# A change to a kernel

A Trainium2 kernel in Tile. Each change is traced through the code before it is run; then its result is given, and at the end why.

## The inputs

From the reference program:

~~~python
kernel_name = 'mk_flamingo_gated_d2_seqx_r8_8509d0'
~~~

The reference program's inputs, by name, type and shape:

~~~text
x: float32 [4, 512, 128]
ctx_1024: float32 [4, 77, 128]
itok_BxS_8_8191: int32 [4, 512]
itok_BxS2_1_8191: int32 [4, 77]
mask_BxSxS2_if1: int32 [4, 512, 77]
g_xattn: float32 [2]
g_ffn: float32 [2]
L0_xattn_Wq: float32 [128, 128]
L0_xattn_Wk: float32 [128, 128]
L0_xattn_Wv: float32 [128, 128]
L0_xattn_Wo: float32 [128, 128]
L0_xattn_bo: float32 [128]
L0_ffn_w_router: float32 [128, 8]
L0_ffn_w1: float32 [8, 128, 512]
L0_ffn_b1: float32 [8, 512]
L0_ffn_w2: float32 [8, 512, 128]
L0_ffn_b2: float32 [8, 128]
L1_xattn_W_q: float32 [128, 128]
L1_xattn_W_k: float32 [128, 128]
L1_xattn_W_v: float32 [128, 128]
L1_xattn_W_o: float32 [128, 128]
L1_ffn_gate_w: float32 [8, 128]
L1_ffn_w1: float32 [512, 8, 128]
L1_ffn_b1: float32 [8, 512]
L1_ffn_w2: float32 [128, 8, 512]
L1_ffn_b2: float32 [8, 128]
~~~

## The kernel

This version passes the check below.

~~~python
from contextlib import ExitStack
import concourse.bass as bass
import concourse.tile as tile
from concourse import mybir
from concourse._compat import with_exitstack
from concourse.masks import make_identity
F32 = mybir.dt.float32
I32 = mybir.dt.int32
BF16 = mybir.dt.bfloat16
AF = mybir.ActivationFunctionType
ALU = mybir.AluOpType
AX = mybir.AxisListType
P = 128
B, S, D = 4, 512, 128
KV = 77
H, HD = 16, 8
NT = S // P
E, F = 8, 512
NC = F // P
HB = 4
EPS = 1e-5
MASKED = -3e38
INV_SQRT_HD = 1.0 / (HD ** 0.5)
SLOPES = [(2.0 ** (-8.0 / H)) ** i for i in range(1, H + 1)]
CAP = B * S // 2
REGION = 2048
UNUSED = CAP
NFULL, NTAIL = 7, 9
MARKS = CAP // P
NBLK = NFULL + NTAIL
W2_AT, B1_AT, B2_AT = F, 2 * F, 2 * F + NC
WROW = 2 * F + NC + D
BIG = 1000.0
PAY = D + 2
SPARE = NFULL * 256 + NTAIL * P
@with_exitstack
def flamingo_kernel(ctx: ExitStack, tc: tile.TileContext, a: dict, out: bass.AP):
    nc = tc.nc
    PSUM = bass.MemoryType.PSUM
    ENG = mybir.EngineType
    const = ctx.enter_context(tc.tile_pool(name="const", bufs=1))
    wpool = ctx.enter_context(tc.tile_pool(name="weights", bufs=1))
    act = ctx.enter_context(tc.tile_pool(name="act", bufs=2))
    small = ctx.enter_context(tc.tile_pool(name="small", bufs=2))
    blk = ctx.enter_context(tc.tile_pool(name="blk", bufs=2))
    keep = ctx.enter_context(tc.tile_pool(name="keep", bufs=2))
    dram = ctx.enter_context(tc.tile_pool(name="dram", bufs=1, space=bass.MemoryType.DRAM))
    ps_mm = ctx.enter_context(tc.tile_pool(name="ps_mm", bufs=6, space=PSUM))
    ps_o = ctx.enter_context(tc.tile_pool(name="ps_o", bufs=1, space=PSUM))
    ctx.enter_context(tc.manual_schedule(engines={ENG.PE, ENG.Activation, ENG.DVE}))
    def bank():
        return ps_mm.tile([P, 512], F32, tag="mm", name="mm")
    def load(name, shape, src, dtype=F32, eng=None):
        t = wpool.tile(shape, dtype, tag=name, name=name)
        (eng or nc.sync).dma_start(out=t, in_=src)
        return t
    x_sb = [wpool.tile([P, NT, D], F32, tag=f"x{b}", name=f"x{b}") for b in range(B)]
    def load_x(b):
        nc.sync.dma_start(out=x_sb[b], in_=a["x"][b].rearrange("(t p) d -> p t d", p=P))
    load_x(0)
    ctxT = load("ctxT", [P, B * KV], a["ctxT"], eng=nc.scalar)
    W = [{}, {}]
    for l in range(2):
        W[l]["wk"] = load(f"wk{l}", [P, 2, D], a[f"wk{l}"], eng=nc.scalar)
        W[l]["wq"] = load(f"wq{l}", [P, 2, D], a[f"wq{l}"], eng=nc.scalar)
        if l == 0:
            wv = load("wv", [P, 2 * D], a["wv"], eng=nc.scalar)
            gates = wpool.tile([P, 4], F32, tag="gates", name="gates")
            nc.scalar.dma_start(out=gates[:, 0:2], in_=a["g_xattn"].partition_broadcast(P))
            nc.scalar.dma_start(out=gates[:, 2:4], in_=a["g_ffn"].partition_broadcast(P))
        W[l]["wo"] = load(f"wo{l}", [D, D], a[f"wo{l}"])
        W[l]["router"] = load(f"router{l}", [D, E], a[f"router{l}"])
        if l == 0:
            load_x(1)
            bo = wpool.tile([P, D], F32, tag="bo", name="bo")
            nc.sync.dma_start(out=bo, in_=a["bo"].partition_broadcast(P))
    load_x(2)
    load_x(3)
    qpos_i = load("qpos_i", [P, B * NT], a["qpos"], dtype=I32)
    kpos_i = wpool.tile([P, B * KV], I32, tag="kpos_i", name="kpos_i")
    nc.sync.dma_start(out=kpos_i, in_=a["kpos"].partition_broadcast(P))
    msk_i, mskT_i = [], []
    for b in range(B):
        msk_i.append(load(f"msk{b}", [P, NT, KV], a["mask"][b].rearrange("(t p) k -> p t k", p=P), dtype=I32))
        mskT_i.append(load(f"mskT{b}", [KV, S], a["maskT"][b], dtype=I32))
    ident = const.tile([P, P], F32, tag="ident", name="ident")
    make_identity(nc, ident)
    mhalf = const.tile([P, NT], F32, tag="mhalf", name="mhalf")
    nc.gpsimd.memset(mhalf, -0.5)
    def counted(name, shape, pattern, base=0, channel_multiplier=0, dtype=F32):
        t = const.tile(shape, dtype, tag=name, name=name)
        nc.gpsimd.iota(
            t, pattern=pattern, base=base, channel_multiplier=channel_multiplier,
            allow_small_or_imprecise_dtypes=True,
        )
        return t
    prow = counted("prow", [P, 1], [[0, 1]], channel_multiplier=1, dtype=I32)
    slot_i = const.tile([P, 2], I32, tag="slot_i", name="slot_i")
    nc.vector.tensor_scalar(slot_i[:, 0:1], prow, 15, None, ALU.bitwise_and)
    nc.vector.tensor_scalar(slot_i[:, 1:2], prow, 4, 1, ALU.arith_shift_right, ALU.bitwise_and)
    slot = const.tile([P, 2], F32, tag="slot", name="slot")
    nc.vector.tensor_copy(slot, slot_i)
    row_r = const.tile([P, 1], F32, tag="row_r", name="row_r")
    row_p = const.tile([P, 1], F32, tag="row_p", name="row_p")
    nc.vector.tensor_scalar(row_r, slot[:, 0:1], float(HD), None, ALU.is_equal)
    nc.vector.tensor_scalar(row_p, slot[:, 0:1], float(HD + 1), None, ALU.is_equal)
    base_slope = const.tile([P, 1], F32, tag="base_slope", name="base_slope")
    for g in range(HB):
        nc.vector.memset(base_slope[32 * g : 32 * g + 32, :], SLOPES[4 * g])
    k_scale, k_ones, k_slope = [], [], []
    for w in range(2):
        own = const.tile([P, 1], F32, tag=f"own{w}", name=f"own{w}")
        nc.vector.tensor_scalar(own, slot[:, 1:2], float(w), None, ALU.is_equal)
        t = const.tile([P, 1], F32, tag=f"k_scale{w}", name=f"k_scale{w}")
        nc.vector.tensor_scalar(t, own, INV_SQRT_HD, None, ALU.mult)
        k_scale.append(t)
        t = const.tile([P, 1], F32, tag=f"k_ones{w}", name=f"k_ones{w}")
        nc.vector.tensor_tensor(t, own, row_r, ALU.mult)
        k_ones.append(t)
        t = const.tile([P, 2], F32, tag=f"k_slope{w}", name=f"k_slope{w}")
        nc.vector.tensor_tensor(own, own, row_p, ALU.mult)
        nc.vector.tensor_tensor(own, own, base_slope, ALU.mult)
        for h in range(2):
            nc.vector.tensor_scalar(t[:, h : h + 1], own, SLOPES[2 * h + w] / SLOPES[0], None, ALU.mult)
        k_slope.append(t)
    ones_pat = const.tile([KV + 1, HB, 32], F32, tag="ones_pat", name="ones_pat")
    nc.vector.memset(ones_pat, 0.0)
    for j in range(HB):
        nc.vector.memset(ones_pat[:, j, j * HD : (j + 1) * HD], 1.0)
    eTs = []
    for i in range(8):
        t = const.tile([KV + 1, S], F32, tag=f"eT{i}", name=f"eT{i}")
        nc.gpsimd.memset(t[64 : KV + 1, :], 1.0)
        eTs.append(t)
    m_pads = []
    for i in range(2):
        t = const.tile([P, NT, 2, P], F32, tag=f"m_pad{i}", name=f"m_pad{i}")
        nc.gpsimd.memset(t, 0.0)
        m_pads.append(t)
    kbs = []
    for l in range(2):
        kbs.append(const.tile([P, 2, 2, B, KV], F32, tag=f"kb{l}", name=f"kb{l}"))
    def keys(l):
        for h in range(2):
            ps = bank()
            nc.tensor.matmul(ps[:, : B * KV], lhsT=W[l]["wk"][:, h, :], rhs=ctxT, start=True, stop=True)
            for w in range(2):
                kb = kbs[l][:, h, w].rearrange("p b k -> p (b k)")
                nc.scalar.activation(
                    kb, ps[:, : B * KV], AF.Identity, bias=k_ones[w][:, 0:1], scale=k_scale[w][:, 0:1]
                )
                if l == 1:
                    nc.vector.scalar_tensor_tensor(kb, kpos, k_slope[w][:, h : h + 1], kb, ALU.mult, ALU.add)
    vbs = [const.tile([KV, 2, HB, HB, 32], F32, tag=f"vb{b}", name=f"vb{b}") for b in range(B)]
    def values(b):
        vb = vbs[b]
        nc.gpsimd.memset(vb, 0.0)
        ps = bank()
        nc.tensor.matmul(ps[:KV, : 2 * D], lhsT=ctxT[:, b * KV : (b + 1) * KV], rhs=wv, start=True, stop=True)
        v = ps[:KV, : 2 * D].rearrange("k (lg j d) -> k lg j d", j=HB, d=HD)
        o = vb.rearrange("k l g j c -> k (l g) j c")
        for j in range(HB):
            nc.vector.tensor_copy(o[:, :, j, j * HD : (j + 1) * HD], v[:, :, j, :])
    class Norm:
        def __init__(self, b):
            self.x = x_sb[b]
        def stats(self):
            x = self.x
            mv = small.tile([P, NT, 2], F32, tag="mv", name="mv", bufs=3)
            for t in range(NT):
                st = small.tile([P, 6], F32, tag="st", name="st", bufs=3)
                nc.vector.bn_stats(st, x[:, t, :])
                nc.vector.bn_aggr(mv[:, t, :], st)
            self.rstd = small.tile([P, NT], F32, tag="rstd", name="rstd", bufs=3)
            nc.gpsimd.tensor_scalar(self.rstd, mv[:, :, 1], EPS, None, ALU.add)
            nc.gpsimd.tensor_tensor(self.rstd, self.rstd, mhalf, ALU.pow)
            self.mv = mv
        def shift(self):
            self.nmr = small.tile([P, NT], F32, tag="nmr", name="nmr", bufs=3)
            nc.vector.scalar_tensor_tensor(self.nmr, self.mv[:, :, 0], -1.0, self.rstd, ALU.mult, ALU.mult)
        def norm(self, xn):
            self.xn = xn
            for t in range(NT):
                nc.scalar.activation(
                    xn[:, t, :D], self.x[:, t, :], AF.Identity, bias=self.nmr[:, t : t + 1],
                    scale=self.rstd[:, t : t + 1],
                )
        def turned(self):
            self.ps = bank()
            for t in range(NT):
                nc.tensor.transpose(self.ps[:, t * P : (t + 1) * P], self.xn[:, t, :D], ident)
            self.xnT = act.tile([P, S], F32, tag="xnT", name="xnT", bufs=3)
            nc.scalar.copy(self.xnT, self.ps)
    class Attention:
        def __init__(self, l, b):
            self.l, self.b = l, b
            self.qa, self.eT, self.ps = {}, {}, None
        def stats(self):
            self.norm = Norm(self.b)
            self.norm.stats()
            if self.l == 1:
                b = self.b
                self.sq = small.tile([P, NT, 2, 8], F32, tag="sq", name="sq")
                nc.gpsimd.tensor_tensor(
                    self.sq.rearrange("p t a x -> p t (a x)"),
                    qpos[:, b * NT : (b + 1) * NT].unsqueeze(2).to_broadcast([P, NT, H]),
                    slopes.unsqueeze(1).to_broadcast([P, NT, H]),
                    ALU.mult,
                )
        def turn(self):
            self.norm.shift()
            self.norm.norm(act.tile([P, NT, D], F32, tag="xn", name="xn"))
            if self.l == 0:
                x = x_sb[self.b]
                nc.gpsimd.tensor_tensor(x, x, gbo.unsqueeze(1).to_broadcast([P, NT, D]), ALU.add)
        def turned(self):
            self.norm.turned()
        def query(self):
            self.q = []
            for h in range(2):
                ps = bank()
                nc.tensor.matmul(ps, lhsT=W[self.l]["wq"][:, h, :], rhs=self.norm.xnT, start=True, stop=True)
                q = act.tile([P, S], F32, tag=f"q{h}", name=f"q{h}")
                nc.scalar.activation(q, ps, AF.Identity, bias=row_p[:, 0:1])
                self.q.append(q)
            self.mx = small.tile([P, NT, 2, 8], F32, tag="mx", name="mx")
        def scores(self, t):
            l, b = self.l, self.b
            ps = [bank() for _ in range(HB)]
            view = [p[:, : 4 * KV].rearrange("p (a w k) -> p a w k", a=2, w=2) for p in ps]
            if l == 1:
                for g in range(HB):
                    nc.tensor.matmul(
                        ps[g][:, : 4 * KV],
                        lhsT=ident16,
                        rhs=msk[b][:, t, :].unsqueeze(1).to_broadcast([P, 4, KV]),
                        start=True,
                        stop=False,
                    )
            for h in range(2):
                for g in range(HB):
                    rows = slice(32 * g, 32 * g + 32)
                    nc.tensor.matmul(
                        view[g][:, h],
                        lhsT=self.q[h][rows, t * P : (t + 1) * P],
                        rhs=kbs[l][rows, h, :, b, :],
                        start=(l == 0),
                        stop=(l == 0 or h == 1),
                    )
            for g in range(HB):
                nc.vector.tensor_reduce(self.mx[:, t, :, 2 * g : 2 * g + 2], view[g], AX.X, ALU.max)
        def lower(self):
            pad = m_pads[(self.l * B + self.b) % 2]
            self.pad = pad
            to = pad.rearrange("p t a (x i) -> p (t a) x i", i=16)[:, :, :, HD]
            mx = self.mx.rearrange("p t a x -> p (t a) x")
            if self.l == 0:
                nc.vector.tensor_scalar(to, mx, -1.0, None, ALU.mult)
            else:
                sq = self.sq.rearrange("p t a x -> p (t a) x")
                nc.vector.tensor_tensor(mx, mx, sq, ALU.subtract)
                nc.vector.scalar_tensor_tensor(to, mx, -1.0, sq, ALU.mult, ALU.subtract)
        def lowered(self):
            for h in range(2):
                ps = bank()
                for t in range(NT):
                    nc.tensor.transpose(ps[:, t * P : (t + 1) * P], self.pad[:, t, h, :], ident)
                qa = act.tile([P, S], F32, tag=f"qa{h}", name=f"qa{h}")
                nc.vector.tensor_tensor(qa, ps, self.q[h], ALU.add)
                self.qa[h] = qa
        def exps(self, j):
            l, b, h, w = self.l, self.b, j // 2, j % 2
            ps = [bank() for _ in range(HB)]
            if l == 1:
                for g in range(HB):
                    nc.tensor.matmul(ps[g][:KV, :], lhsT=ident16[:KV, :KV], rhs=mskT[b], start=True, stop=False)
            for g in range(HB):
                rows = slice(32 * g, 32 * g + 32)
                nc.tensor.matmul(
                    ps[g][:KV, :], lhsT=kbs[l][rows, h, w, b, :], rhs=self.qa[h][rows, :],
                    start=(l == 0), stop=True,
                )
            self.eT[j] = [eTs[4 * (j % 2) + g] for g in range(HB)]
            for g in range(HB):
                nc.scalar.activation(self.eT[j][g][:KV, :], ps[g][:KV, :], AF.Exp)
        def sums(self, j):
            if j == 0:
                self.o = ps_o.tile([P, S], F32, tag="o", name="o")
            for g in range(HB):
                nc.tensor.matmul(
                    self.o[g * 32 : (g + 1) * 32, :], lhsT=vbs[self.b][:, self.l, g, j, :],
                    rhs=self.eT[j][g][:KV, :], start=(j == 0), stop=(j == HB - 1),
                )
        def dens(self, j):
            n = KV + self.l
            if j == 0:
                self.den = ps_o.tile([P, S], F32, tag="den", name="den")
            for g in range(HB):
                nc.tensor.matmul(
                    self.den[g * 32 : (g + 1) * 32, :], lhsT=ones_pat[:n, j, :],
                    rhs=self.eT[j][g][:n, :], start=(j == 0), stop=(j == HB - 1),
                )
        def den_out(self):
            self.den_sb = act.tile([P, S], F32, tag="den_sb", name="den_sb", bufs=1)
            nc.scalar.copy(self.den_sb, self.den)
            self.oT = act.tile([P, S], F32, tag="oT", name="oT", bufs=1)
            nc.scalar.copy(self.oT, self.o)
        def invert(self):
            ps = bank()
            for t in range(NT):
                ts = slice(t * P, (t + 1) * P)
                nc.tensor.transpose(ps[:, ts], self.den_sb[:, ts], ident)
            rden = small.tile([P, NT, H], F32, tag="rden", name="rden")
            nc.vector.reciprocal(rden, ps.rearrange("p (t h d) -> p t h d", t=NT, d=HD)[:, :, :, 0])
            self.rden = act.tile([P, NT * H, HD], F32, tag="rdens", name="rdens", bufs=1)
            nc.scalar.copy(self.rden, rden.rearrange("p t h -> p (t h)").unsqueeze(2).to_broadcast([P, NT * H, HD]))
        def ratio(self):
            ps = bank()
            for t in range(NT):
                ts = slice(t * P, (t + 1) * P)
                nc.tensor.transpose(ps[:, ts], self.rden[:, t * H : (t + 1) * H, :].rearrange("p h d -> p (h d)"), ident)
            nc.vector.tensor_tensor(self.oT, self.oT, ps, ALU.mult)
        def finish(self):
            x = x_sb[self.b]
            ps = bank()
            for t in range(NT):
                ts = slice(t * P, (t + 1) * P)
                nc.tensor.matmul(ps[:, ts], lhsT=self.oT[:, ts], rhs=W[self.l]["wo"], start=True, stop=True)
            xf = x.rearrange("p t d -> p (t d)")
            nc.vector.scalar_tensor_tensor(xf, ps, gates[:, self.l : self.l + 1], xf, ALU.mult, ALU.add)
    class Routing:
        def __init__(self, l, group):
            self.l, self.group = l, group
            self.carry = None
            self.scatters = []
        def stats(self, b):
            self.b = b
            self.norm = Norm(b)
            self.norm.stats()
        def turn(self):
            self.norm.shift()
            self.rows = act.tile([P, 2, NT, PAY], F32, tag="rows", name="rows", bufs=3)
            self.norm.norm(self.rows[:, 0])
            nc.gpsimd.tensor_copy(self.rows[:, 1, :, :D], self.rows[:, 0, :, :D])
            nc.gpsimd.tensor_copy(self.rows[:, :, :, D + 1], pair_at[:, self.b % 2])
        def turned(self):
            self.norm.turned()
        def logits(self):
            ps = bank()
            lg = ps[:, : NT * E].rearrange("p (t e) -> p t e", e=E)
            for t in range(NT):
                nc.tensor.matmul(
                    lg[:, t, :], lhsT=self.norm.xnT[:, t * P : (t + 1) * P], rhs=W[self.l]["router"],
                    start=True, stop=True,
                )
            p = self.sm("prob")
            r1 = self.sm("r1", (P, NT))
            nc.vector.tensor_reduce(r1, lg, AX.X, ALU.max)
            nc.vector.tensor_tensor(p, lg, self.wide(r1), ALU.subtract)
            nc.scalar.activation(p, p, AF.Exp)
            self.p = p
        def sm(self, name, shape=(P, NT, E)):
            return small.tile(list(shape), F32, tag=name, name=name, bufs=2)
        def wide(self, v):
            return v.unsqueeze(2).to_broadcast([P, NT, E])
        def choose(self):
            sm, wide, p = self.sm, self.wide, self.p
            rank_b = rank.unsqueeze(1).to_broadcast([P, NT, E])
            r2 = sm("r2", (P, NT))
            nc.vector.tensor_reduce(r2, p, AX.X, ALU.add)
            nc.vector.reciprocal(r2, r2)
            nc.vector.tensor_tensor(p, p, wide(r2), ALU.mult)
            gw = sm("gw", (P, 2, NT))
            pick = sm("pick", (P, 2, NT, E))
            self.pick = pick
            def first(q, n):
                m = gw[:, n, :]
                nc.vector.tensor_reduce(m, q, AX.X, ALU.max)
                s = sm(f"s{n}")
                nc.vector.tensor_tensor(s, q, wide(m), ALU.is_equal)
                nc.vector.tensor_tensor(s, s, rank_b, ALU.mult)
                c = sm(f"c{n}", (P, NT))
                nc.vector.tensor_reduce(c, s, AX.X, ALU.max)
                nc.vector.tensor_tensor(pick[:, n], s, wide(c), ALU.is_equal)
            first(p, 0)
            q = sm("q")
            nc.vector.scalar_tensor_tensor(q, pick[:, 0], -2.0, p, ALU.mult, ALU.add)
            first(q, 1)
            nc.vector.tensor_scalar(
                self.rows[:, :, :, D], gw, gates[:, 2 + self.l : 3 + self.l], None, ALU.mult
            )
        def count(self):
            sm, pick = self.sm, self.pick
            m = sm("m")
            nc.vector.tensor_tensor(m, pick[:, 0], pick[:, 1], ALU.add)
            before = sm("before", (P, NT + 1, E))
            if self.carry is None:
                nc.vector.memset(before[:, 0, :], 0.0)
            else:
                nc.vector.tensor_copy(before[:, 0, :], self.carry)
            for t in range(NT):
                nc.vector.tensor_tensor(before[:, t + 1, :], before[:, t, :], m[:, t, :], ALU.add)
            self.carry = before[:, NT, :]
            self.ps = bank()
            place = self.ps[:, : NT * E]
            nc.tensor.matmul(place, lhsT=upper, rhs=m.rearrange("p t e -> p (t e)"), start=True, stop=False)
            nc.tensor.matmul(
                place, lhsT=ones, rhs=before[:, :NT, :].rearrange("p t e -> p (t e)"), start=False, stop=True
            )
        def send(self):
            pl = self.sm("pl")
            nc.vector.tensor_tensor(
                pl, self.ps[:, : NT * E].rearrange("p (t e) -> p t e", e=E),
                region.unsqueeze(1).to_broadcast([P, NT, E]), ALU.add,
            )
            v = self.sm("v", (P, 2, NT, E))
            nc.vector.tensor_tensor(v, self.pick, pl.unsqueeze(1).to_broadcast([P, 2, NT, E]), ALU.mult)
            f = self.sm("f", (P, 2, NT))
            nc.vector.tensor_reduce(f, v, AX.X, ALU.add)
            to = small.tile([P, 2, NT], I32, tag="rows_to", name="rows_to", bufs=3)
            nc.vector.tensor_copy(to, f)
            self.left = [(self.rows, to, t, k) for t in range(NT) for k in range(2)]
        def scatter(self, n=2):
            for rows, to, t, k in self.left[:n]:
                i = nc.gpsimd.indirect_dma_start(
                    out=xgs[self.l][self.group][:, :],
                    out_offset=bass.IndirectOffsetOnAxis(ap=to[:, k, t : t + 1], axis=0),
                    in_=rows[:, k, t, :],
                    in_offset=None,
                )
                for other in self.scatters:
                    tc.declare_no_dep(i.ins, other.ins, reason="each pair has a row of its own")
                self.scatters.append(i)
            self.left = self.left[n:]
        def table(self):
            def sm(name, shape):
                return small.tile(list(shape), F32, tag=name, name=name, bufs=1)
            ps = bank()
            n = ps[:, :E]
            nc.tensor.matmul(n, lhsT=ones, rhs=self.carry, start=True, stop=True)
            over = sm("over", (P, E, MARKS))
            nc.vector.tensor_tensor(
                over, n.unsqueeze(2).to_broadcast([P, E, MARKS]), mark.unsqueeze(1).to_broadcast([P, E, MARKS]),
                ALU.is_gt,
            )
            o4 = over.rearrange("p e (i two) -> p e i two", two=2)
            ft = sm("ft", (P, 2, E))
            nc.vector.tensor_reduce(ft[:, 0, :], o4[:, :, :, 1], AX.X, ALU.add)
            nc.vector.tensor_reduce(ft[:, 1, :], o4[:, :, :, 0], AX.X, ALU.add)
            nc.vector.tensor_tensor(ft[:, 1, :], ft[:, 1, :], ft[:, 0, :], ALU.subtract)
            low = sm("low", (P, 2, E, E))
            for k in range(2):
                nc.vector.tensor_tensor(
                    low[:, k], ft[:, k, :].unsqueeze(1).to_broadcast([P, E, E]), below, ALU.mult
                )
            first = sm("first", (P, 2, E))
            nc.vector.tensor_reduce(first, low, AX.X, ALU.add)
            at = sm("at", (P, E, MARKS // 2))
            nc.vector.tensor_scalar(at, o4[:, :, :, 1], -BIG, BIG, ALU.mult, ALU.add)
            nc.vector.tensor_tensor(at, at, first[:, 0, :].unsqueeze(2).to_broadcast([P, E, MARKS // 2]), ALU.add)
            nc.vector.tensor_tensor(at, at, nth, ALU.add)
            hit = sm("hit", (P, (MARKS // 2 + 1) * E))
            nc.vector.scalar_tensor_tensor(
                hit[:, : MARKS // 2 * E], at.rearrange("p e i -> p (e i)"), full_no, full_row, ALU.is_equal, ALU.mult
            )
            tail = sm("tail", (P, E))
            nc.vector.tensor_scalar(tail, ft[:, 1, :], -BIG, BIG + NBLK - 1, ALU.mult, ALU.add)
            nc.vector.tensor_tensor(tail, tail, first[:, 1, :], ALU.subtract)
            row = sm("row", (P, E))
            nc.vector.scalar_tensor_tensor(row, ft[:, 0, :], 256.0, row_of[:, :, 0], ALU.mult, ALU.add)
            nc.vector.scalar_tensor_tensor(hit[:, MARKS // 2 * E :], tail, block_no, row, ALU.is_equal, ALU.mult)
            begin = sm("begin", (P, 1))
            nc.vector.tensor_reduce(begin, hit, AX.X, ALU.add)
            ps = bank()
            nc.tensor.transpose(ps[:1, :P], begin, ident)
            begins = small.tile([1, NBLK], I32, tag="begins", name="begins", bufs=1)
            nc.vector.tensor_scalar(begins, ps[:1, :NBLK], float(UNUSED), None, ALU.add)
            _, self.begins = nc.values_load_multi_w_load_instructions(
                begins, engines=(ENG.SP,), min_val=0, max_val=(E - 1) * REGION + CAP - P,
                skip_runtime_bounds_check_because="it is a block's first row, from a table of such rows",
            )
    class Blocks:
        def __init__(self, routing):
            self.r, self.l, self.group = routing, routing.l, routing.group
            self.w, self.x, self.xT, self.h = {}, {}, {}, {}
            self.scatters = []
        def size(self, i):
            return 2 if i < NFULL else 1
        def at(self, i):
            return 256 * i if i < NFULL else 256 * NFULL + P * (i - NFULL)
        def load_w(self, i):
            if i >= NBLK:
                return
            w = blk.tile([P, WROW], F32, tag="w", name="w", bufs=5)
            e = nc.s_assert_within(
                self.r.begins[i] >> 11, 0, E - 1,
                skip_runtime_bounds_check_because="a row lies in the region of an expert",
            )
            nc.sync.dma_start(out=w, in_=a[f"experts{self.l}"][bass.ds(e * P, P), :])
            self.w[i] = w
        def load_x(self, i):
            if i >= NBLK:
                return
            n = self.size(i)
            x = blk.tile([P, 2, PAY], F32, tag="xb", name="xb", bufs=6)
            nc.sync.dma_start(
                out=x[:, :n, :],
                in_=xgs[self.l][self.group][bass.ds(self.r.begins[i], n * P), :].rearrange("(s p) d -> p s d", p=P),
            )
            self.x[i] = x
        def turn(self, i):
            if i >= NBLK:
                return
            n, x = self.size(i), self.x[i]
            ps = bank()
            for s in range(n):
                nc.tensor.transpose(ps[:, s * P : (s + 1) * P], x[:, s, :D], ident)
            xT = blk.tile([P, 2 * P], F32, tag="xbT", name="xbT", bufs=2)
            nc.vector.tensor_copy(xT[:, : n * P], ps[:, : n * P])
            self.xT[i] = xT
        def up(self, i):
            if i >= NBLK:
                return
            n, w, xT = self.size(i) * P, self.w[i], self.xT.pop(i)
            h = blk.tile([P, NC, 2 * P], F32, tag="h", name="h", bufs=2)
            self.h[i] = h
            for half in range(2):
                ps = bank()
                for g in range(2):
                    c = 2 * half + g
                    nc.tensor.matmul(
                        ps[:, g * 256 : g * 256 + n], lhsT=w[:, c * P : (c + 1) * P], rhs=xT[:, :n],
                        start=True, stop=True,
                    )
                for g in range(2):
                    c = 2 * half + g
                    nc.scalar.activation(
                        h[:, c, :n], ps[:, g * 256 : g * 256 + n], AF.Gelu_apprx_tanh, bias=w[:, B1_AT + c : B1_AT + c + 1]
                    )
        def down(self, i):
            n, w, h, x = self.size(i), self.w.pop(i), self.h.pop(i), self.x.pop(i)
            y = bank()
            for s in range(n):
                for c in range(NC):
                    nc.tensor.matmul(
                        y[:, s * P : (s + 1) * P],
                        lhsT=h[:, c, s * P : (s + 1) * P],
                        rhs=w[:, W2_AT + c * P : W2_AT + (c + 1) * P],
                        start=(c == 0),
                        stop=(c == NC - 1),
                    )
            yb = blk.tile([P, 2, D], F32, tag="yb", name="yb", bufs=4)
            nc.vector.tensor_tensor(
                yb[:, :n, :],
                y[:, : n * P].rearrange("p (s d) -> p s d", s=n),
                w[:, B2_AT:].unsqueeze(1).to_broadcast([P, n, D]),
                ALU.add,
            )
            nc.vector.tensor_tensor(
                yb[:, :n, :], yb[:, :n, :], x[:, :n, D : D + 1].to_broadcast([P, n, D]), ALU.mult
            )
            to = blk.tile([P, 2], I32, tag="to", name="to", bufs=4)
            nc.vector.tensor_tensor(to[:, :n], x[:, :n, D + 1], spare[:, self.at(i) // P : self.at(i) // P + n], ALU.max)
            for s in range(n):
                k = nc.gpsimd.indirect_dma_start(
                    out=yks[self.l][self.group][:, :],
                    out_offset=bass.IndirectOffsetOnAxis(ap=to[:, s : s + 1], axis=0),
                    in_=yb[:, s, :],
                    in_offset=None,
                )
                for other in self.scatters:
                    tc.declare_no_dep(k.ins, other.ins, reason="each pair has a row of its own")
                self.scatters.append(k)
        def begin(self):
            for i in range(3):
                self.load_w(i)
            for i in range(4):
                self.load_x(i)
            self.turn(0)
            self.up(0)
            self.turn(1)
        def run(self, others):
            others = list(others)
            def other():
                if others:
                    others.pop(0)()
            for i in range(NBLK):
                self.load_w(i + 3)
                self.load_x(i + 4)
                self.up(i + 1)
                other()
                self.turn(i + 2)
                self.down(i)
                other()
            while others:
                other()
    def combine(l, b):
        x = x_sb[b]
        y = act.tile([P, 2, NT, D], F32, tag="y", name="y")
        for k in range(2):
            at = SPARE + k * CAP + b % 2 * S
            nc.sync.dma_start(out=y[:, k], in_=yks[l][b // 2][at : at + S, :].rearrange("(t p) d -> p t d", p=P))
        for k in range(2):
            nc.vector.tensor_tensor(x, x, y[:, k], ALU.add)
        if l == 1:
            nc.sync.dma_start(out=out[b].rearrange("(t p) d -> p t d", p=P), in_=x)
    at = [[Attention(l, b) for b in range(B)] for l in range(2)]
    at[0][0].stats()
    nc.scalar.activation(gates, gates, AF.Tanh)
    gbo = const.tile([P, D], F32, tag="gbo", name="gbo")
    nc.vector.tensor_scalar(gbo, bo, gates[:, 0:1], None, ALU.mult)
    keys(0)
    at[0][0].turn()
    at[0][0].turned()
    at[0][0].query()
    values(0)
    rank = const.tile([P, E], F32, tag="rank", name="rank")
    region = const.tile([P, E], F32, tag="region", name="region")
    below = const.tile([P, E, E], F32, tag="below", name="below")
    nc.gpsimd.memset(below, 0.0)
    for e in range(E):
        nc.gpsimd.memset(rank[:, e : e + 1], float(E - e))
        nc.gpsimd.memset(region[:, e : e + 1], float(REGION * e))
        if e:
            nc.gpsimd.memset(below[:, e, :e], 1.0)
    ones = const.tile([P, P], F32, tag="ones", name="ones")
    nc.gpsimd.memset(ones, 1.0)
    upper = const.tile([P, P], F32, tag="upper", name="upper")
    nc.gpsimd.affine_select(
        upper, ones, pattern=[[1, P]], compare_op=ALU.is_gt, fill=0.0, base=0, channel_multiplier=-1
    )
    mark = counted("mark", [P, MARKS], [[P, MARKS]])
    nth = counted("nth", [P, E, MARKS // 2], [[0, E], [1, MARKS // 2]])
    block_no = counted("block_no", [P, 1], [[0, 1]], channel_multiplier=1)
    row_of = counted("row_of", [P, E, MARKS // 2], [[REGION, E], [256, MARKS // 2]], base=-UNUSED)
    pair_at = counted(
        "pair_at", [P, 2, 2, NT], [[S, 2], [CAP, 2], [P, NT]], base=SPARE, channel_multiplier=1
    )
    spare = counted("spare", [P, SPARE // P], [[P, SPARE // P]], channel_multiplier=1)
    fill = const.tile([P, 2, CAP // P * PAY], F32, tag="fill", name="fill")
    nc.gpsimd.memset(fill, 0.0)
    xgs, yks = [], []
    for l in range(2):
        xgs.append([dram.tile([E * REGION, PAY], F32, tag=f"xg{l}{g}", name=f"xg{l}{g}") for g in range(2)])
        yks.append([dram.tile([SPARE + 2 * CAP, D], F32, tag=f"yk{l}{g}", name=f"yk{l}{g}") for g in range(2)])
    def clear(l, g):
        xg = xgs[l][g]
        for e in range(0, E, 2):
            nc.sync.dma_start(
                out=xg[e * REGION : (e + 2) * REGION, :].rearrange("(r q) d -> r (q d)", r=2)[:, : CAP * PAY].rearrange(
                    "r (p f) -> p r f", p=P
                ),
                in_=fill,
            )
        nc.sync.dma_start(
            out=xg[UNUSED : UNUSED + 256, :].rearrange("(p r) d -> p (r d)", p=P),
            in_=fill.rearrange("p r f -> p (r f)")[:, : 2 * PAY],
        )
    clear(0, 0)
    clear(0, 1)
    def block_table():
        odd_i = const.tile([P, 1], I32, tag="odd_i", name="odd_i")
        nc.gpsimd.iota(odd_i, pattern=[[0, 1]], base=NFULL, channel_multiplier=1)
        nc.vector.tensor_scalar(odd_i, odd_i, 1, None, ALU.bitwise_and)
        second = const.tile([P, 1], F32, tag="second", name="second")
        nc.vector.tensor_copy(second, odd_i)
        half_no = const.tile([P, 1], F32, tag="half_no", name="half_no")
        nc.vector.tensor_tensor(half_no, block_no, second, ALU.add)
        nc.vector.tensor_scalar(half_no, half_no, -0.5, 0.5 * NFULL, ALU.mult, ALU.add)
        late = const.tile([P, 1], F32, tag="late", name="late")
        nc.vector.tensor_scalar(late, block_no, float(NFULL), None, ALU.is_ge)
        full_no = const.tile([P, 1], F32, tag="full_no", name="full_no")
        nc.vector.tensor_tensor(full_no, half_no, late, ALU.mult)
        nc.vector.tensor_tensor(full_no, full_no, block_no, ALU.add)
        nc.vector.tensor_tensor(second, second, late, ALU.mult)
        nc.vector.tensor_scalar(second, second, float(P), None, ALU.mult)
        full_row = const.tile([P, E * MARKS // 2], F32, tag="full_row", name="full_row")
        nc.vector.tensor_scalar(full_row, row_of.rearrange("p e i -> p (e i)"), second, None, ALU.add)
        return full_no, full_row
    def second_layer():
        qpos = const.tile([P, B * NT], F32, tag="qpos", name="qpos")
        nc.gpsimd.tensor_copy(qpos, qpos_i)
        kpos = const.tile([P, B * KV], F32, tag="kpos", name="kpos")
        nc.gpsimd.tensor_copy(kpos, kpos_i)
        slopes = const.tile([P, H], F32, tag="slopes", name="slopes")
        for g in range(HB):
            for h in range(2):
                for w in range(2):
                    i = 8 * h + 2 * g + w
                    nc.gpsimd.memset(slopes[:, i : i + 1], SLOPES[4 * g + 2 * h + w])
        ident16 = const.tile([P, P], BF16, tag="ident16", name="ident16")
        nc.gpsimd.tensor_copy(ident16, ident)
        return qpos, kpos, slopes, ident16
    msk, mskT = [], []
    def mask(b):
        m = const.tile([P, NT, KV], BF16, tag=f"mb{b}", name=f"mb{b}")
        nc.gpsimd.tensor_scalar(m, msk_i[b], 0.0, MASKED, ALU.is_equal, ALU.mult)
        mT = const.tile([KV, S], BF16, tag=f"mbT{b}", name=f"mbT{b}")
        nc.gpsimd.tensor_scalar(mT, mskT_i[b], 0.0, MASKED, ALU.is_equal, ALU.mult)
        msk.append(m)
        mskT.append(mT)
    def first_scores(l):
        A = at[l]
        def stats(b):
            if l == 1:
                combine(0, b)
            A[b].stats()
        def pair(*f):
            return lambda: [g() for g in f]
        head = [lambda: stats(0), A[0].turn, A[0].turned, A[0].query] if l else []
        return head + [
            lambda: A[0].scores(0),
            lambda: (A[0].scores(1), stats(1)),
            lambda: (A[0].scores(2), A[1].turn()),
            lambda: (A[0].scores(3), A[1].turned()),
            lambda: (A[0].lower(), A[1].query()),
            A[0].lowered,
        ]
    for f in first_scores(0):
        f()
    for l in range(2):
        A = at[l]
        routings = [Routing(l, g) for g in range(2)]
        for b in range(B):
            more, rest, past = b + 1 < B, b + 2 < B, b > 0
            R = routings[(b - 1) // 2] if past else None
            late = routings[(b - 2) // 2] if b > 1 else None
            A[b].exps(0)
            if past:
                A[b - 1].invert()
            if more:
                A[b + 1].scores(0)
            if past:
                A[b - 1].ratio()
            if late:
                late.choose()
            A[b].exps(1)
            if past:
                A[b - 1].finish()
            A[b].sums(0)
            if more:
                A[b + 1].scores(1)
            A[b].dens(0)
            if past:
                R.stats(b - 1)
            if late:
                late.count()
                late.send()
                late.scatter(2)
            if l == 0:
                if more:
                    values(b + 1)
                mask(b)
            A[b].exps(2)
            if rest:
                if l == 1:
                    combine(0, b + 2)
                A[b + 2].stats()
            if past:
                R.turn()
            A[b].sums(1)
            if more:
                A[b + 1].scores(2)
            A[b].dens(1)
            if late:
                late.scatter(2)
                if b == 3:
                    late.table()
            A[b].exps(3)
            if past:
                R.turned()
            if rest:
                A[b + 2].turn()
            A[b].sums(2)
            if more:
                A[b + 1].scores(3)
            A[b].dens(2)
            if past:
                R.logits()
            if rest:
                A[b + 2].turned()
            if more:
                A[b + 1].lower()
            if late:
                late.scatter(2)
            A[b].sums(3)
            A[b].dens(3)
            A[b].den_out()
            if more:
                A[b + 1].lowered()
            if rest:
                A[b + 2].query()
            if late:
                late.scatter(2)
            if l == 0 and b == 0:
                full_no, full_row = block_table()
                qpos, kpos, slopes, ident16 = second_layer()
                clear(1, 0)
                clear(1, 1)
            if l == 0 and b == 1:
                keys(1)
        R = routings[1]
        blocks = [Blocks(r) for r in routings]
        blocks[0].begin()
        b = B - 1
        blocks[0].run([
            A[b].invert,
            A[b].ratio,
            A[b].finish,
            lambda: (R.choose(), R.count()),
            lambda: R.stats(b),
            lambda: (R.send(), R.scatter(8)),
            R.turn,
            R.turned,
            R.logits,
            R.choose,
            R.count,
            lambda: (R.table(), R.send(), R.scatter(8)),
        ])
        blocks[1].begin()
        blocks[1].run(first_scores(1) if l == 0 else [lambda: None] * 20 + [lambda: combine(1, 0), lambda: combine(1, 1)])
    for b in range(2, B):
        combine(1, b)
_OUT = ((B, S, D), "float32")
def _laid_out(i):
    import numpy as np
    def c(v):
        return np.ascontiguousarray(v)
    i = {k: np.asarray(v) for k, v in i.items()}
    a = {
        "x": c(i["x"]),
        "ctxT": c(i["ctx_1024"].reshape(B * KV, D).T),
        "qpos": c(i["itok_BxS_8_8191"].reshape(B * NT, P).T),
        "kpos": c(i["itok_BxS2_1_8191"].reshape(B * KV)),
        "mask": c(i["mask_BxSxS2_if1"]),
        "maskT": c(i["mask_BxSxS2_if1"].transpose(0, 2, 1)),
        "g_xattn": c(i["g_xattn"]),
        "g_ffn": c(i["g_ffn"]),
        "bo": c(i["L0_xattn_bo"]),
        "router0": c(i["L0_ffn_w_router"]),
        "router1": c(i["L1_ffn_gate_w"].T),
    }
    v = []
    for l, names in enumerate((("Wq", "Wk", "Wv", "Wo"), ("W_q", "W_k", "W_v", "W_o"))):
        q, k, w, o = (i[f"L{l}_xattn_{m}"].T for m in names)
        for n, m in (("wq", q), ("wk", k)):
            wide = np.zeros((D, 2, HB, 2, 16), np.float32)
            wide[..., :HD] = m.reshape(D, HB, 2, 2, HD).transpose(0, 2, 1, 3, 4)
            a[f"{n}{l}"] = wide.reshape(D, 2, D)
        a[f"wo{l}"] = c(o)
        v.append(w)
    a["wv"] = c(np.concatenate(v, 1))
    w1 = (i["L0_ffn_w1"], i["L1_ffn_w1"].transpose(1, 2, 0))
    w2 = (i["L0_ffn_w2"], i["L1_ffn_w2"].transpose(1, 2, 0))
    for l in range(2):
        rows = np.empty((E, P, WROW), np.float32)
        rows[:, :, :W2_AT] = w1[l]
        rows[:, :, W2_AT:B1_AT] = w2[l].reshape(E, NC, P, D).transpose(0, 2, 1, 3).reshape(E, P, NC * D)
        rows[:, :, B1_AT:B2_AT] = i[f"L{l}_ffn_b1"].reshape(E, NC, P).transpose(0, 2, 1)
        rows[:, :, B2_AT:] = i[f"L{l}_ffn_b2"][:, None, :]
        a[f"experts{l}"] = rows.reshape(E * P, WROW)
    return a
def kernel(**inputs):
    import concourse.bacc as bacc
    from concourse.bass_utils import run_bass_kernel_spmd
    nc = bacc.Bacc("TRN2", target_bir_lowering=False, num_devices=1)
    arrays, args = {}, {}
    for name, v in _laid_out(inputs).items():
        arrays[f"in_{name}"] = v
        args[name] = nc.dram_tensor(f"in_{name}", v.shape, mybir.dt.from_np(v.dtype), kind="ExternalInput").ap()
    out = nc.dram_tensor("out_0", _OUT[0], F32, kind="ExternalOutput").ap()
    with tile.TileContext(nc) as tc:
        flamingo_kernel(tc, args, out)
    r = run_bass_kernel_spmd(nc, [arrays], core_ids=[0])
    return r.results[0]["out_0"]
~~~

## The check

Each version is built for the chip and then run in the instruction-level simulator with its race detector on. The run must end, and the outputs must be finite and agree with the reference within bounds. A version can fail by a data race, a semaphore race, a deadlock, NaN or inf, wrong values, a read of memory that it has not written, or a refusal by the build. The simulator fills memory that was never written with NaN and refuses most reads of bytes that still belong to an earlier tile. Tile gives a tile its slot at its first write; tiles of one tag take their slots in the order in which the code first writes them, while other ready work may be reordered; a deadlock over slots is found when the kernel is built.

## Change 1, to the kernel above

~~~diff
--- before.py
+++ after.py
@@ -353,42 +353,43 @@
                     lg[:, t, :], lhsT=self.norm.xnT[:, t * P : (t + 1) * P], rhs=W[self.l]["router"],
                     start=True, stop=True,
                 )
-            p = self.sm("prob")
+            self.d = self.sm("d")
             r1 = self.sm("r1", (P, NT))
             nc.vector.tensor_reduce(r1, lg, AX.X, ALU.max)
-            nc.vector.tensor_tensor(p, lg, self.wide(r1), ALU.subtract)
-            nc.scalar.activation(p, p, AF.Exp)
-            self.p = p
+            nc.vector.tensor_tensor(self.d, lg, self.wide(r1), ALU.subtract)
+            self.p = self.sm("p")
+            nc.scalar.activation(self.p, self.d, AF.Exp)
         def sm(self, name, shape=(P, NT, E)):
             return small.tile(list(shape), F32, tag=name, name=name, bufs=2)
         def wide(self, v):
             return v.unsqueeze(2).to_broadcast([P, NT, E])
+        def first(self, q, n):
+            s, c = self.sm(f"s{n}"), self.sm(f"c{n}", (P, NT))
+            nc.vector.scalar_tensor_tensor(
+                s, q, 0.0, rank.unsqueeze(1).to_broadcast([P, NT, E]), ALU.is_ge, ALU.mult
+            )
+            nc.vector.tensor_reduce(c, s, AX.X, ALU.max)
+            nc.vector.tensor_tensor(self.pick[:, n], s, self.wide(c), ALU.is_equal)
         def choose(self):
-            sm, wide, p = self.sm, self.wide, self.p
-            rank_b = rank.unsqueeze(1).to_broadcast([P, NT, E])
+            sm = self.sm
+            self.pick = sm("pick", (P, 2, NT, E))
+            self.first(self.d, 0)
+            q, self.m1 = sm("q"), sm("m1", (P, NT))
+            nc.vector.scalar_tensor_tensor(q, self.pick[:, 0], MASKED, self.d, ALU.mult, ALU.add)
+            nc.vector.tensor_reduce(self.m1, q, AX.X, ALU.max)
+            self.e1 = sm("e1", (P, NT))
+            nc.scalar.activation(self.e1, self.m1, AF.Exp)
+            self.q = q
+        def choose_second(self):
+            sm, q, self.chosen = self.sm, self.q, self.rows
+            nc.vector.tensor_tensor(q, q, self.wide(self.m1), ALU.subtract)
+            self.first(q, 1)
             r2 = sm("r2", (P, NT))
-            nc.vector.tensor_reduce(r2, p, AX.X, ALU.add)
+            nc.vector.tensor_reduce(r2, self.p, AX.X, ALU.add)
             nc.vector.reciprocal(r2, r2)
-            nc.vector.tensor_tensor(p, p, wide(r2), ALU.mult)
-            gw = sm("gw", (P, 2, NT))
-            pick = sm("pick", (P, 2, NT, E))
-            self.pick = pick
-            def first(q, n):
-                m = gw[:, n, :]
-                nc.vector.tensor_reduce(m, q, AX.X, ALU.max)
-                s = sm(f"s{n}")
-                nc.vector.tensor_tensor(s, q, wide(m), ALU.is_equal)
-                nc.vector.tensor_tensor(s, s, rank_b, ALU.mult)
-                c = sm(f"c{n}", (P, NT))
-                nc.vector.tensor_reduce(c, s, AX.X, ALU.max)
-                nc.vector.tensor_tensor(pick[:, n], s, wide(c), ALU.is_equal)
-            first(p, 0)
-            q = sm("q")
-            nc.vector.scalar_tensor_tensor(q, pick[:, 0], -2.0, p, ALU.mult, ALU.add)
-            first(q, 1)
-            nc.vector.tensor_scalar(
-                self.rows[:, :, :, D], gw, gates[:, 2 + self.l : 3 + self.l], None, ALU.mult
-            )
+            gate = gates[:, 2 + self.l : 3 + self.l]
+            nc.vector.tensor_scalar(self.rows[:, 0, :, D], r2, gate, None, ALU.mult)
+            nc.vector.scalar_tensor_tensor(self.rows[:, 1, :, D], self.e1, gate, r2, ALU.mult, ALU.mult)
         def count(self):
             sm, pick = self.sm, self.pick
             m = sm("m")
@@ -415,11 +416,10 @@
             )
             v = self.sm("v", (P, 2, NT, E))
             nc.vector.tensor_tensor(v, self.pick, pl.unsqueeze(1).to_broadcast([P, 2, NT, E]), ALU.mult)
-            f = self.sm("f", (P, 2, NT))
-            nc.vector.tensor_reduce(f, v, AX.X, ALU.add)
             to = small.tile([P, 2, NT], I32, tag="rows_to", name="rows_to", bufs=3)
-            nc.vector.tensor_copy(to, f)
-            self.left = [(self.rows, to, t, k) for t in range(NT) for k in range(2)]
+            with nc.allow_low_precision(reason="one whole number and zeros"):
+                nc.vector.tensor_reduce(to, v, AX.X, ALU.add)
+            self.left = [(self.chosen, to, t, k) for t in range(NT) for k in range(2)]
         def scatter(self, n=2):
             for rows, to, t, k in self.left[:n]:
                 i = nc.gpsimd.indirect_dma_start(
@@ -601,7 +601,7 @@
             at = SPARE + k * CAP + b % 2 * S
             nc.sync.dma_start(out=y[:, k], in_=yks[l][b // 2][at : at + S, :].rearrange("(t p) d -> p t d", p=P))
         for k in range(2):
-            nc.vector.tensor_tensor(x, x, y[:, k], ALU.add)
+            (nc.gpsimd if l == 0 else nc.vector).tensor_tensor(x, x, y[:, k], ALU.add)
         if l == 1:
             nc.sync.dma_start(out=out[b].rearrange("(t p) d -> p t d", p=P), in_=x)
     at = [[Attention(l, b) for b in range(B)] for l in range(2)]
@@ -734,6 +734,8 @@
                 A[b - 1].ratio()
             if late:
                 late.choose()
+                if not more:
+                    late.choose_second()
             A[b].exps(1)
             if past:
                 A[b - 1].finish()
@@ -744,9 +746,12 @@
             if past:
                 R.stats(b - 1)
             if late:
-                late.count()
-                late.send()
-                late.scatter(2)
+                if more:
+                    late.choose_second()
+                else:
+                    late.count()
+                    late.send()
+                    late.scatter(8)
             if l == 0:
                 if more:
                     values(b + 1)
@@ -763,8 +768,9 @@
                 A[b + 1].scores(2)
             A[b].dens(1)
             if late:
-                late.scatter(2)
-                if b == 3:
+                if more:
+                    late.count()
+                else:
                     late.table()
             A[b].exps(3)
             if past:
@@ -781,8 +787,9 @@
                 A[b + 2].turned()
             if more:
                 A[b + 1].lower()
-            if late:
-                late.scatter(2)
+            if late and more:
+                late.send()
+                late.scatter(4)
             A[b].sums(3)
             A[b].dens(3)
             A[b].den_out()
@@ -791,7 +798,7 @@
             if rest:
                 A[b + 2].query()
             if late:
-                late.scatter(2)
+                late.scatter(4)
             if l == 0 and b == 0:
                 full_no, full_row = block_table()
                 qpos, kpos, slopes, ident16 = second_layer()
@@ -807,13 +814,15 @@
             A[b].invert,
             A[b].ratio,
             A[b].finish,
-            lambda: (R.choose(), R.count()),
-            lambda: R.stats(b),
-            lambda: (R.send(), R.scatter(8)),
+            R.choose,
+            R.choose_second,
+            lambda: (R.stats(b), R.count()),
+            R.send,
             R.turn,
-            R.turned,
-            R.logits,
+            lambda: (R.turned(), R.scatter(4)),
+            lambda: (R.logits(), R.scatter(4)),
             R.choose,
+            R.choose_second,
             R.count,
             lambda: (R.table(), R.send(), R.scatter(8)),
         ])
~~~

### Trace

1. The diff, in order.
 - `logits`: tag `prob` becomes `d` (difference) and `p` (its exponential).
 - `first`: becomes a method; compares with 0.0 and multiplies by `rank` in one instruction.
 - `choose`: works on `d`; makes `pick`, `q`, `m1`, `e1`.
 - `choose_second`: new; records `self.chosen`, makes `r2`, and writes column D of `rows`.
 - `send`: reduces straight into the I32 `to`; `left` carries `self.chosen`.
 - `combine`: the add moves to GpSimd for l = 0.
 - Main loop: at b = 2, `choose`, `choose_second`, `count`, `send` spread out; at b = 3, done early with `scatter(8)`.
 - `run` list: 14 entries instead of 12.

2. First choice. `d = lg - r1` is exactly 0 at the maximum and negative elsewhere, so `ALU.is_ge` with 0.0 gives 1 only at maxima. Times `rank` (8 down to 1), `c` is the rank of the lowest tied expert, at least 1. `is_equal` against `c` leaves one 1 per token; the zeros in `s` cannot match.

3. Second choice. `q = pick*MASKED + d`: the chosen entry is -3e38, within fp32 range; others stay at `d`. `m1` is the second largest, at most 0. `q - m1` is 0 at the second choice, and the masked entry is -3e38 plus a small magnitude, still finite. With a tie at the top, m1 = 0 and e1 = 1, which is right.

4. Weights. Formerly p was normalised and the two largest taken. Now the first is exp(0)/sum = `r2`, and the second is `e1*r2`, both times `gate`. `r2` is the reciprocal of the sum of `self.p`. The algebra agrees. Both outputs are [P, NT] strided slices of `rows`, and inputs are [P, NT]; `gate` is a [P, 1] fp32 SBUF scalar. The three-operand form with an AP scalar is already used in `finish`.

5. Does the shared Routing object mix batches? At l, b = 1, R = routings[0] handles batch 0: `rows`, `d`, `p` of batch 0. At b = 2, `late` and `R` are both routings[0].
 - `late.choose()` reads batch 0's `d`.
 - `R.stats(1)` changes `b` and `norm` only.
 - `late.choose_second()` then sets `chosen = rows`, still batch 0's, and reads batch 0's `p`.
 - `R.turn()` replaces `rows` with batch 1's.
 - `late.count()` reads batch 0's `pick`.
 - `R.logits()` replaces `d` and `p`, whose old values have been consumed; it does not touch `pick` or `self.ps`.
 - `late.send()` reads `pick` and `self.ps` of batch 0, and uses `self.chosen`. So `chosen` exists precisely for the replaced `rows`.

6. At b = 3, late = routings[0] (batch 1) and R = routings[1] (batch 2), distinct objects. `choose`, `choose_second`, `count`, `send`, `scatter(8)`, then `table` with `carry` covering batches 0 and 1. Batch 0's eight went out at b = 2 as 4 + 4. The trailing `scatter(4)` at b = 3 iterates an empty list.

7. The `run` list: 3 choose, 4 choose_second (chosen = batch 2), 5 stats and count, 6 send, 7 turn (new rows), 8 turned and 4 scatters, 9 logits and 4 scatters, 10 choose, 11 choose_second (chosen = batch 3), 12 count, 13 table, send, 8 scatters. `left` is empty before the second send. There are 32 calls to `other()`, so all run, before `blocks[1].begin()`. `R.stats(3)` at 5 follows `finish` at 2.

8. PSUM slots: is `self.ps` now held too long? At b = 2, between `count` and `send`, PE writes banks for `exps(3)` (4), `turned` (1), `scores(3)` (4), `logits` (1): ten tiles against six slots, with one held. Formerly send followed count at once in this loop; the run list's gaps were about four tiles. If slots were handed out in strict rotation, the sixth new bank would need the held slot, whose reader comes later on DVE than the reductions of `scores(3)`, and the in-order engines would lock.

9. That rotation is not how slots are described: a slot comes from a pool of free ones at the first write. With one held, five remain. `exps(3)` takes four, released by its Exps; `turned` takes a fifth, released by the ACT copy; `scores(3)` needs four at once, released by reductions preceding `send` on DVE; `logits` takes one, released by the subtraction. At b = 2 `rest` is false, so nothing further is asked. The peak within any single step is 4 + 1 held, so program order itself is a feasible order.

10. In the run list, count at 5 and send at 6 enclose only `up` (2 banks). Count at 12 and send at 13 enclose turn 1, down 1, table 2: fits even under rotation.

11. Other tags with bufs=2: `pick` is next allocated one choose later, after the previous send. `d`, `p`, `q`, `m1`, `e1`, `r2` are read before their second successor. `before` keeps carry until the next count or table. `rows` with bufs=3: the fourth tile (batch 3, entry 7) follows batch 0's last scatter at b = 2. `rows_to` likewise.

12. The I32 reduction: `v` holds one whole number and zeros per row, at most about 15 thousand, exact in fp32 and on conversion. `allow_low_precision` surrounds that reduce, the builder check most likely to object. The accumulator-read rule on int32 concerns a different instruction.

13. `combine` on GpSimd: `x` and `y` are SBUF fp32, and the Trainium skill's GPSIMD engine reference bars PSUM from that engine. The next reader, `bn_stats` on DVE, gets its semaphore from the tracked dependency on `x`. `y` is released after both adds; layer 1 stays on vector, before the output DMA.

14. New ACT work: `e1` waits on `m1` from DVE, whose inputs all come earlier in program order, so no engine cycle arises. Space grows by some hundred bytes, with `gw` and `f` gone.

15. Weighing: values and batch bookkeeping close. The riskiest new access is the read of `self.ps` in `send` at b = 2, long after `count`; it closes on free-pool allocation with `bufs=6`, five being enough for the work between. A smaller risk is the I32 reduce, closed by `allow_low_precision`. The forecast is a pass, with deadlock the main alternative.

Verdict before the run: it passes the check (chance of passing: 80 in 100).

### Result

The version passed the check.

## Why change 1 passed

A near version read memory that it had not written, or went out of bounds:

~~~text
RuntimeError: Attempt to read data for sbuf tensor rows_1162 (id: 184) accessed memory that's partially uninitialized
~~~

From that version to this one:

~~~diff
--- before.py
+++ after.py
@@ -382,5 +382,5 @@
             self.q = q
         def choose_second(self):
-            sm, q = self.sm, self.q
+            sm, q, self.chosen = self.sm, self.q, self.rows
             nc.vector.tensor_tensor(q, q, self.wide(self.m1), ALU.subtract)
             self.first(q, 1)
@@ -420,5 +420,5 @@
             with nc.allow_low_precision(reason="one whole number and zeros"):
                 nc.vector.tensor_reduce(to, v, AX.X, ALU.add)
-            self.left = [(self.rows, to, t, k) for t in range(NT) for k in range(2)]
+            self.left = [(self.chosen, to, t, k) for t in range(NT) for k in range(2)]
         def scatter(self, n=2):
             for rows, to, t, k in self.left[:n]:
~~~

The place most easily broken is the pass b = 2, where `late` and `R` are both `routings[0]`. There `late.choose_second()` writes the weights into column D of batch 0's `rows`. Then `R.turn()` rebinds `self.rows` to batch 1's tile, and only afterwards does the moved `late.send()` build `self.left`.

`self.chosen = self.rows`, taken in `choose_second`, keeps batch 0's tile under its own name. `self.left` then pairs that tile with the `to` computed from batch 0's `pick`.

The near version put `self.rows` into `self.left`. At that point it names batch 1's tile: `turn` has filled columns `:D` and D + 1, but column D is written only by batch 1's `choose_second`, in the pass b = 3. Each scatter reads whole rows, `in_=rows[:, k, t, :]`, so one column was never written. This agrees with the message's `rows_1162` being "partially uninitialized"; the message does not give the batch, so b = 2 is likely rather than named. Had that column been filled, batch 1's data would still have gone to batch 0's places (not run).

The deciding rule comes from the code: a Python attribute read after rebinding names the new tile. The simulator's refusal of unwritten bytes exposes it.

On a chip. No chip run of this version is shown, and a pass in the simulator leaves that open.

The trace in hindsight. The forecast was right. Step 5 decided it: it follows the rebinding by `R.turn()` before `late.send()` and says `chosen` exists "precisely for the replaced `rows`", which is what the near run confirms. Step 15 ranked the long hold of `self.ps` as riskiest. The pass settles that doubt for the build and the simulator: six banks suffice with ten tiles requested between `count` and `send` (4 + 1 + 4 + 1, recounted). It also settles that the builder accepts the I32 reduction under `allow_low_precision`.

To carry over. When a consumer such as `send` is moved past a method that rebinds an attribute for the next batch, check which tile each attribute names at the new point and whether every column the consumer reads has been written there.
